# A change to a kernel

A Trainium2 kernel in raw Bass. Each change is traced through the code before it is run; then its result is given, and at the end why.

## The inputs

From the reference program:

~~~python
kernel_name = 'mk_adaln_ffn_d2_seqx_r4_6dad5e'
~~~

The reference program's inputs, by name, type and shape:

~~~text
x: float32 [8, 256, 1024]
itok_B_0_7: int32 [8]
itok_B_0_23: int32 [8]
L0_cond_W: float32 [1024, 1024]
L0_cond_Wr: float32 [8, 1024]
L0_cond_A: float32 [8, 16, 1024]
L0_cond_B: float32 [8, 1024, 16]
L0_ffn_route_w: float32 [8, 1024]
L0_ffn_A: float32 [8, 16, 1024]
L0_ffn_Bw: float32 [8, 1024, 16]
L1_cond_W: float32 [1024, 1024]
L1_cond_b: float32 [1024]
L1_cond_lora_As: float32 [32, 1024, 16]
L1_cond_lora_Bs: float32 [32, 16, 1024]
L1_ffn_W_base: float32 [1024, 1024]
L1_ffn_b_base: float32 [1024]
L1_ffn_W_router: float32 [8, 1024]
L1_ffn_A: float32 [8, 16, 1024]
L1_ffn_B: float32 [8, 1024, 16]
~~~

## The kernel

This version passes the check below. Parts that the changes do not touch are left out, as marked.

~~~python
from contextlib import ExitStack
import concourse.bass as bass
from concourse import mybir
P = 128
F32 = mybir.dt.float32
F32R = mybir.dt.float32r
U32 = mybir.dt.uint32
I32 = mybir.dt.int32
ALU = mybir.AluOpType
ACT = mybir.ActivationFunctionType
NB, TPB, K, E, R, D = 8, 2, 8, 8, 16, 1024
ER = E * R
RC = E + ER
MC = RC + D
ZC = R + RC
DW = 256
SW = (R + MC - DW) // 2
KH = K // 2
Y_OF = [(0, DW - ZC), (DW - ZC, SW), (DW - ZC + SW, SW)]
CHUNKS = [(0, DW - R), (DW - R, SW), (DW - R + SW, SW)]
def adaln_ffn(nc, xT, lang_ids, slot_ids, W0, R0, A0, B0, Bw, W1, b1, lora_As, lora_Bs, F0, F1, F2, b_base, B1, out):
    C0C = ER + E + RC
    LANG_BIAS = 5.0
# ... lines 24 to 27 left out
    with ctx:
        def sb(name, shape, dt=F32, where=None):
            return (where or ctx).enter_context(nc.sbuf_tensor(name, shape, dt))
        def twin(name, shape, where=None):
            with ExitStack() as landing:
                raw = sb(f"{name}_raw", shape, where=landing)
            return sb(name, shape, F32R, where), raw
        def sem(name):
# ... lines 36 to 41 stand in the diff
        D0lo = sb("D0lo", [P, RC], F32R)
        Ebuf = sb("Ebuf", [96, RC], F32R)
        asraw = sb("asraw", [P, K, R])
        ws_hi, ws = [sb("ws_hi0", [P, D], F32R)], [twin("ws_lo0", [P, D])]
# ... lines 46 to 48 left out
        ws_lo = [t for t, _ in ws]
        ybuf = [sb(f"ybuf{i}", [P, D]) for i in range(2)]
        x_raw0 = sb("x_raw0", [P, 2 * D])
        ident = sb("ident", [P, P])
        iota = sb("iota", [P, E])
        ids = sb("ids", [1, 2 * NB], I32)
        lang = sb("lang", [P, NB], I32)
        langf = sb("langf", [P, NB])
        bias = sb("bias", [P, NB * E])
# ... lines 58 to 60 left out
        hg, wh, wz = sb("hg", [P, ER]), sb("wh", [P, ER]), sb("wz", [P, ER])
# ... lines 62 to 65 left out
        def gate_tiles(n):
            return dict(lg=sb(f"lg{n}", [P, E]), mx=sb(f"mx{n}", [P, 8]), ix=sb(f"ix{n}", [P, 8], U32),
                        ixf=sb(f"ixf{n}", [P, 2]), ex=sb(f"ex{n}", [P, 1]), den=sb(f"den{n}", [P, 1]),
# ... lines 69 to 86 stand in the diff
            with ExitStack() as raw:
                G_raw.append(sb(f"G_raw{p}", [P, 7, 2, SW], where=raw))
            G.append(sb(f"G{p}", [P, 7, 2, SW], F32R))
        right_factors(0)
        Mdir = sb("Mdir", [P, 2, K, DW], F32R)
# ... lines 92 to 101 stand in the diff
                Wb_of[c] = [sb(f"WbThi{c}", [P, K, CHUNKS[c][1]], F32R, second),
                            *twin(f"WbTlo{c}", [P, K, CHUNKS[c][1]], second)]
        B1Thi, (B1Tlo, B1raw) = ws_hi[0], ws[0]
# ... lines 105 to 113 left out
        banks = ctx.enter_context(nc.psum_tensor("banks", [P, 8, 512], F32))
        p0, pt = banks[:, 3, :], banks[:, 4, :]
# ... lines 116 to 118 left out
        pt_h1, pt_hg, pt_wz, pt_wh = (pt[:, P * i:P * (i + 1)] for i in range(4))
        ident_ready = sem("ident_ready")
        gp_step = sem("gp_step")
# ... lines 122 to 138 stand in the diff
        acc_step = sem("acc_step")
        bias_done, brow_hi, brow_lo = sem("bias_done"), sem("brow_hi"), sem("brow_lo")
        w1_hi, w1_lo = sem("w1_hi"), sem("w1_lo")
        m_done, m_hi, m_lo = sem("m_done"), sem("m_hi"), sem("m_lo")
        g_hi, g_lo, m_kept = sem("g_hi"), sem("g_lo"), sem("m_kept")
# ... lines 144 to 148 left out
        xT_hi, xT_lo = sem("xT_hi"), sem("xT_lo")
# ... lines 150 to 156 left out
        z0_done, wh_ready, twh_done = sem("z0_done"), sem("wh_ready"), sem("twh_done")
        whT_hi, whT_lo = sem("whT_hi"), sem("whT_lo")
        x1w_done, x1_sum = sem("x1w_done"), sem("x1_sum")
        m_ident, x2_in = sem("m_ident"), [sem(f"x2_in{i}") for i in range(2)]
# ... lines 161 to 169 left out
        def rows(t, k):
            return t[:, k * P:(k + 1) * P]
# ... lines 172 to 178 left out
        def split_of(hi, lo, k):
            return rows(hi, k), rows(lo, k)
        M_BANKS = [0, 5]
        M_ROWS = [p + par * KH for p in range(KH) for par in range(2)]
        LAST = K - 2
        def m_psum(par, c):
            n = CHUNKS[c][1]
# ... lines 186 to 191 stand in the diff
            return G[p][:, which, 0, :], G[p][:, which, 1, :]
        def right_raw(p, which):
            return G_raw[p][:, which, 1, :]
        def direct(which, row):
            return Mdir[:, which, row, R:DW]
        def m_lo_at(s, step):
            return 7 * (s // 2) + 3 * (s % 2) + step if s < 4 else 11 + s
        def m_hi_at(s, step):
            return 3 * s + step if s < 4 else 9 + s
        BIAS_PARTS = [(0, 400, 0), (400, 400, 5), (800, MC - 800, 0)]
# ... lines 202 to 219 stand in the diff
            return raw[:, i * D + j * KH * P:i * D + (j + 1) * KH * P]
        def left_of(turn):
            return dict(A11=LX[turn], A21=LY[turn], A12=LZ, A22=LV,
                        S1=LY[1 - turn], S2=LX[1 - turn], S3=LY[turn], S4=LX[turn])
        A_ORDER = [("A11", 0, 0, 2), ("A21", 1, 0, 4), ("A12", 0, 1, 5), ("A22", 1, 1, 3)]
# ... lines 225 to 231 left out
            if not isinstance(n, int) or n > 0:
                eng.wait_ge(s, n)
        @block.sync
# ... lines 235 to 284 stand in the diff
                for p, src in blocks:
                    sp.dma_start(Ebuf[p:p + R, :].bitcast(F32), src[bass.ds(b * R, R), 0:RC]).then_inc(e_in, 16)
            def load_fb(b):
                for p, src in blocks:
                    sp.dma_start(Fbuf[p:p + R, :].bitcast(F32), src[bass.ds(b * R, R), RC:MC]).then_inc(f_in, 16)
            def load_as(b, guard):
                slot = sp.value_load(ids[0:1, bass.ds(NB + b, 1)], min_val=0, max_val=lora_As.shape[0] - 1)
# ... lines 292 to 294 left out
                    sp.wait_ge(as_lo, b)
                sp.dma_start(asraw[:, :, :], src).then_inc(as_in, 16)
            def load_x(b, half, raw):
# ... lines 298 to 305 stand in the diff
            sp.dma_start(fe_hi_dram[P:P + 1, :], b_acc[0:1, :]).then_inc(fe_stored, 16)
            sp.dma_start(fe_lo_dram[P:P + 1, :], b_acc[32:33, :]).then_inc(fe_stored, 16)
            sp.wait_ge(fe_stored, 64)
            sp.wait_ge(memsets_done, 2)
            load_e(0)
            for p, src in blocks[0:2]:
                sp.dma_start(Ebuf[p + R:p + R + 1, :].bitcast(F32), src[P:P + 1, 0:RC]).then_inc(e_in, 16)
            sp.wait_ge(m_done, m_count(LAST, 2))
# ... lines 314 to 316 left out
            for p, src in blocks[0:2]:
                sp.dma_start(Fbuf[p + R:p + R + 1, :].bitcast(F32), src[P:P + 1, RC:MC]).then_inc(f_in, 16)
# ... lines 319 to 363 left out
        def _(gp):
# ... lines 365 to 396 left out
            def slot(b, turn, has_a, has_n):
# ... lines 398 to 404 left out
                if has_n:
                    gp.wait_ge(wh_ready, a + 2)
# ... lines 407 to 413 left out
            slot(NB - 1, 1, False, False)
        @block.scalar
        def _(act):
# ... lines 417 to 453 stand in the diff
                act.wait_ge(landed, nth)
                for h in range(2):
                    act.activation(half_of(xs[0], h), raw_block(raw, half, h), ACT.Copy).then_inc(xT_hi, 1)
            def exp0(t):
                act.wait_ge(max0_ready, t + 1)
                act.activation(G0["ex"][:, :], G0["mx"][:, 0:1], ACT.Exp, bias=G0["mx"][:, 1:2], scale=-1.0)\
                   .then_inc(exp0_ready, 1)
# ... lines 461 to 464 left out
            def hgT_part(t):
                wait_earlier(act, z0_done, t)
                hi_half(thg_done, t + 1, hgThi[:, :], pt_hg, hgT_hi)
            def whT_part(t, half):
                wait_earlier(act, x1w_done, (t - half) * 2)
                hi_half(twh_done, t + 1, whThi[:, half * P:(half + 1) * P], pt_wh, whT_hi)
# ... lines 471 to 495 left out
            def y_c11(b):
# ... lines 497 to 499 left out
                act.activation(ybuf[0][:, y0:y0 + n], ca, ACT.Copy).then_inc(y_act, 1)
# ... lines 501 to 506 left out
            def as_part(b):
                act.wait_ge(as_in, b * 16 + 16)
                wait_earlier(act, h1_done, b * 2)
                act.activation(Mdir[:, 0, :, 0:R], asraw[:, :, :], ACT.Copy).then_inc(as_hi, 1)
            def keep_fe(c):
# ... lines 512 to 540 stand in the diff
                keep(direct(0, row), m_psum(par, 0), m_hi)
                if p == 2:
                    keep(m_raw[:, 2 * par, :], m_psum(par, 1), m_kept)
                    keep(m_raw[:, 2 * par + 1, :], m_psum(par, 2), m_kept)
                elif par == 0:
                    keep(right(p, B11)[0], m_psum(par, 1), m_hi)
                    keep(right_raw(p, T3), m_psum(par, 2), m_hi)
                    act.wait_ge(m_lo, m_lo_at(s, 3))
# ... lines 549 to 643 left out
        def _(dve):
            def lo(out_, src, hi, scale=1.0):
                return dve.scalar_tensor_tensor(out=out_, in0=src, scalar=scale, in1=hi.bitcast(F32),
                                                op0=ALU.mult, op1=ALU.subtract)
# ... lines 648 to 700 stand in the diff
            def spread(out_, h, g):
                return dve.tensor_tensor(out_.rearrange("p (e r) -> p e r", e=E), h.rearrange("p (e r) -> p e r", e=E),
                                         g[:, :].unsqueeze(2).broadcast_to([P, E, R]), ALU.mult)
            def gates0(t, b, meanwhile=None):
                dve.wait_ge(p0_done, t + 1)
                dve.tensor_tensor(G0["lg"][:, :], p0[:, ER:ER + E], bias[:, bass.ds(b * E, E)], ALU.add).then_inc(lg0_ready, 1)
                iota_there()
                dve.wait_ge(lg0_ready, t + 1)
                gates_from(G0, G0["lg"][:, :], t, g0_step, max0_ready, exp0_ready, meanwhile)
                wait_earlier(dve, thg_done, t)
                spread(hg[:, :], p0[:, 0:ER], G0["g"]).then_inc(hg_ready, 1)
# ... lines 712 to 765 left out
            def hgT_part(t):
                dve.wait_ge(hgT_hi, t + 1)
                lo(hgTlo[:, :], pt_hg, hgThi[:, :]).then_inc(hgT_lo, 1)
            def whT_part(t, half):
                dve.wait_ge(whT_hi, t + 1)
                s = slice(half * P, (half + 1) * P)
                lo(whTlo[:, s], pt_wh, whThi[:, s]).then_inc(whT_lo, 1)
# ... lines 773 to 775 left out
            def x1_add(q, g, raw, bank=x1w):
                dve.wait_ge(x1w_done, q * 4 + g + 1)
                dve.tensor_tensor(raw_quarter(raw, g), by_half(bank), raw_quarter(raw, g), ALU.add).then_inc(x1_sum, 1)
# ... lines 779 to 837 left out
            def hs_part(t, half):
# ... lines 839 to 843 left out
                lo(hs[:, 64:64 + R], zd[half][:, 0:R], hs[:, 0:R]).then_inc(hs_ready, 1)
            def as_part(b):
                dve.wait_ge(as_hi, b + 1)
                lo(Mdir[:, 1, :, 0:R], asraw[:, :, :], Mdir[:, 0, :, 0:R]).then_inc(as_lo, 1)
            def keep_fe(c):
# ... lines 849 to 879 stand in the diff
                        nth = 2 * k + n
                        dve.wait_ge(acc_step, 3 * nth + c - 1 if nth else 1)
                        dve.scalar_tensor_tensor(out=b_acc[:, c0:c0 + w], in0=Wb_of[c][n][:, k, :].bitcast(F32),
                                                 scalar=bcol[:, k:k + 1], in1=b_acc[:, c0:c0 + w],
                                                 op0=ALU.mult, op1=ALU.add).then_inc(acc_step, 1)
            def add_ident(s):
                par, row = s % 2, M_ROWS[s]
                parts = y_parts(row)
                dve.wait_ge(m_done, m_count(s, parts[-1][0]))
                for c, at, o0, n in parts:
                    diag = m_psum(par, c)[:, at:at + n]
                    ins = dve.tensor_tensor(diag, diag, ident[:, o0:o0 + n], ALU.add)
                ins.then_inc(m_ident, 1)
            def sub(out_, a, b, ready):
                return dve.tensor_tensor(out_, a, b, ALU.subtract).then_inc(ready, 1)
            def lo_right(p, which, src, ready=None):
                hi, low = right(p, which)
# ... lines 897 to 906 stand in the diff
                    dve.wait_ge(m_hi, m_hi_at(s, 2))
                    lo_right(p, B11, m_psum(par, 1), m_lo)
                    dve.wait_ge(m_hi, m_hi_at(s, 3))
                    sub(right_raw(p, T1), right_raw(p, T3), m_psum(par, 1), m_lo)
                elif p < 2:
                    dve.wait_ge(m_hi, m_hi_at(s, 3))
# ... lines 913 to 916 left out
                    dve.wait_ge(m_lo, m_lo_at(s, 3))
                    sub(right_raw(p, T4), m_psum(par, 1), right_raw(p, T2), m_lo)
# ... lines 919 to 926 stand in the diff
            as_part(0)
            for c, (c0, n, _) in enumerate(BIAS_PARTS):
# ... lines 929 to 1031 left out
        @block.tensor
        def _(pe):
            def three(out_, l, r, start, stop, **kw):
# ... lines 1035 to 1069 stand in the diff
                    ins = three(p0[:, 0:C0C], left(k), (C0hi[:, k, :], C0lo[:, k, :]),
                                k == 0, k == K - 1, skip_group_check=True)
                ins.then_inc(p0_done, 1)
            def turn_small(s, nth, dst, src, done):
                pe.wait_ge(s, nth)
                pe.transpose(dst, src, ident[:, :]).then_inc(done, 1)
            def add_lora0(t):
                pe.wait_ge(hgT_lo, t + 1)
                three(p0[:, ER + E:C0C], (hgThi[:, :], hgTlo[:, :]), (D0hi[:, :], D0lo[:, :]), False, True,
                      skip_group_check=True).then_inc(z0_done, 1)
            def ffn0(q, g, bank):
                for n in range(2):
# ... lines 1082 to 1150 stand in the diff
            m_chunk(0, 1)
            pe.wait_ge(acc_step, 1 + 6 * K)
            pe.wait_ge(gp_step, 3)
            pe.wait_ge(m_lo, m_lo_at(K - 1, 1))
            def bias_part(c):
                c0, n, _ = BIAS_PARTS[c]
                pe.matmul(bias_psum(c), ones[:, :], b_acc[:, c0:c0 + n], start=True, stop=True).then_inc(bias_done, 1)
# ... lines 1158 to 1169 left out
            def slot(b, turn, has_a, has_n, first=False):
                m, a, n, q = b * 2, b * 2 + 2, b * 2 + 4, b + 1
                left = left_of(turn)
                PRODUCTS = [("A11", B11, ca, True), ("S2", T2, cb, True), ("A22", T4, ce, True), ("S1", T1, cd, True),
# ... lines 1174 to 1322 left out
def kernel(**inputs):
# ... lines 1324 to 1331 left out
    def by_er(t):
        return t.transpose(0, 2, 1).reshape(ER, D)
    ffn1 = by_c(_np.concatenate([W_router, A1.reshape(ER, D), Wb]))
# ... lines 1335 to 1341 stand in the diff
        Bw=by_er(Bw),
        W1=W1.reshape(K, P, K, P).transpose(2, 1, 0, 3).reshape(K, P, D),
# ... lines 1344 to 1352 stand in the diff
    arrays, args = {}, []
    for name, t in laid.items():
        a = _np.ascontiguousarray(t)
        arrays[f"in_{name}_dram"] = a
        args.append(nc.dram_tensor(f"in_{name}_dram", a.shape, _mybir.dt.from_np(a.dtype), kind="ExternalInput").ap())
# ... lines 1358 to 1361 left out
~~~

## The check

Each version is built for the chip and then run in the instruction-level simulator with its race detector on. The run must end, and the outputs must be finite and agree with the reference within bounds. A version can fail by a data race, a semaphore race, a deadlock, NaN or inf, wrong values, a read of memory that it has not written, or a refusal by the build. The simulator fills memory that was never written with NaN and refuses most reads of bytes that still belong to an earlier tile. The race detector takes semaphore waits and drains, with what follows from them, as order. Queue order serves between TensorE's matmuls and transposes, except in the row-tile case below; on another engine it does not order a compute instruction's write after an earlier compute instruction's read, whatever the distance. It also counts as data races, when nothing orders them, two engines on one PSUM bank and 32-partition quadrant, reads included; two matmuls from different row tiles of one tiling mode into one bank and quadrant; and two Pool instructions in which different Q7 cores both read or both write the same 16 partitions, the cores being counted from each operand's start partition. A wait on an engine's compute instruction covers its earlier compute instructions. Most reads of SBUF or PSUM bytes last written under another tensor's name are refused, padding included.

## Change 1, to the kernel above

~~~diff
--- before.py
+++ after.py
@@ -36,6 +36,8 @@
             return ctx.enter_context(nc.semaphore(name))
         C0hi = sb("C0hi", [P, K, C0C], F32R)
         C0lo, C0raw = twin("C0lo", [P, K, C0C])
+        with ExitStack() as adapters:
+            b0hi, (b0lo, b0raw) = sb("b0hi", [P, D], F32R, adapters), twin("b0lo", [P, D], adapters)
         BwThi = sb("BwThi", [P, D], F32R)
         BwTlo, BwTraw = twin("BwTlo", [P, D])
         D0hi = sb("D0hi", [P, RC], F32R)
@@ -69,18 +71,6 @@
                         w=sb(f"w{n}", [P, 2]), ga=sb(f"ga{n}", [P, E]), gb=sb(f"gb{n}", [P, E]),
                         g=sb(f"g{n}", [P, E]))
         G0, G1, GT = gate_tiles("c"), gate_tiles("f"), gate_tiles("t")
-        with ExitStack() as first:
-            R0T, R0raw = twin("R0T", [P, K, 2 * RC], first)
-            R0Thi, R0Tlo, R0raw = R0T[:, :, 0:RC], R0T[:, :, RC:2 * RC], R0raw[:, :, RC:2 * RC]
-            b0hi, (b0lo, b0raw) = sb("b0hi", [P, D], F32R, first), twin("b0lo", [P, D], first)
-            w0s_hi, w0s = list(ws_hi), list(ws)
-            for i in range(2, K):
-                w0s_hi.append(sb(f"w0s_hi{i}", [P, D], F32R, first))
-                w0s.append(twin(f"w0s_lo{i}", [P, D], first))
-            w0s_lo, w0raw = [t for t, _ in w0s], [raw for _, raw in w0s]
-            hsum = [sb(f"c0_sum{i}", [P, 4 * RC], where=first) for i in range(2)]
-            bshi, (bslo, bsraw) = sb("bshi", [P, D], F32R, first), twin("bslo", [P, D], first)
-        xT_first = [w0s_hi[2:4], w0s_lo[2:4]]
         w1raw = x_raw1[:, D:2 * D]
         G, G_raw = [], []
         def right_factors(p):
@@ -92,10 +82,22 @@
         with ExitStack() as fe:
             fe_keep = [sb("fe_keep_hi", [P, MC], F32R, fe), sb("fe_keep_lo", [P, MC], F32R, fe)]
         with ExitStack() as fold:
-            b_acc, m_raw = sb("b_acc", [P, MC], where=fold), sb("m_raw", [P, 4, SW], where=fold)
+            b_acc = sb("b_acc", [P, MC], where=fold)
+            with ExitStack() as second_tile:
+                xT_second = [sb("xT_second_hi", [P, D], F32R, second_tile), sb("xT_second_lo", [P, D], F32R, second_tile)]
+            m_raw = sb("m_raw", [P, 4, SW], where=fold)
         slot_u = [sb(f"left{i}", [P, 2, KH * P], F32R) for i in range(3)]
         hsT = [sb(f"hsT{i}", [96, P], F32R) for i in range(2)]
+        with ExitStack() as first:
+            R0T, R0raw = twin("R0T", [P, K, 2 * RC], first)
+            R0Thi, R0Tlo, R0raw = R0T[:, :, 0:RC], R0T[:, :, RC:2 * RC], R0raw[:, :, RC:2 * RC]
+            bs_hi_t, (bs_lo_t, bs_place) = sb("bs_hi_t", [P, D], F32R, first), twin("bs_lo_t", [P, D], first)
+            with ExitStack() as landing:
+                bs_raw = sb("bs_raw", [P, D], where=landing)
+            w0s_hi, w0s = sb("w0s_hi", [P, D], F32R, first), twin("w0s_lo", [P, D], first)
         right_factors(1)
+        W0_RING = [(w0s_hi, *w0s), (ws_hi[0], *ws[0]), (ws_hi[1], *ws[1]), (bs_hi_t, bs_lo_t, bs_place)]
+        xT_first = [[w0s_hi, w0s[0]], xT_second]
         with ExitStack() as second:
             Wb_of = [None, None, None]
             for c in (1, 2, 0):
@@ -122,17 +124,17 @@
         memsets_done = sem("memsets_done")
         bias_step = sem("bias_step")
         ids_in, lang_in, bcol_in, bbase_in = sem("ids_in"), sem("lang_in"), sem("bcol_in"), sem("bbase_in")
-        r0_in, r0_hi, r0_lo = [sem(f"r0_in{i}") for i in range(2)], sem("r0_hi"), sem("r0_lo")
-        w0_half_in, w0_in = sem("w0_half_in"), [sem(f"w0_in{i}") for i in range(K)]
-        w0_hi, w0_lo, w0_used = sem("w0_hi"), sem("w0_lo"), sem("w0_used")
+        r0_in, r0_hi, r0_lo = sem("r0_in"), sem("r0_hi"), sem("r0_lo")
+        w0_in, w0_hi, w0_lo = [sem(f"w0_in{i}") for i in range(K)], sem("w0_hi"), sem("w0_lo")
+        wf_in, wf_hi, wf_lo = [sem(f"wf_in{i}") for i in range(5)], sem("wf_hi"), sem("wf_lo")
         b0_in, b0_hi, b0_lo = sem("b0_in"), sem("b0_hi"), sem("b0_lo")
         bs_in, bs_hi, bs_lo = sem("bs_in"), sem("bs_hi"), sem("bs_lo")
         a0_in, a0_hi, a0_lo = sem("a0_in"), sem("a0_hi"), sem("a0_lo")
         x0_in = [sem(f"x0_in{i}") for i in range(2)]
-        f_raw_in, f_hi, f_lo = [sem(f"f_raw_in{i}") for i in range(5)], sem("f_hi"), sem("f_lo")
+        f_raw_in, f_hi, f_lo = [sem(f"f_raw_in{i}") for i in range(11)], sem("f_hi"), sem("f_lo")
         w1_in, bw_in, bw_hi, bw_lo = sem("w1_in"), sem("bw_in"), sem("bw_hi"), sem("bw_lo")
         b1_in, b1_hi, b1_lo = sem("b1_in"), sem("b1_hi"), sem("b1_lo")
-        c0_done = sem("c0_done")
+        c0_used = sem("c0_used")
         c0_half, c0_sum, c0_hi, c0_lo = sem("c0_half"), sem("c0_sum"), sem("c0_hi"), sem("c0_lo")
         d0w_done, d0w_hi, d0w_lo = sem("d0w_done"), sem("d0w_hi"), sem("d0w_lo")
         fe_done, fe_hi, fe_lo, fe_stored = sem("fe_done"), sem("fe_hi"), sem("fe_lo"), sem("fe_stored")
@@ -186,6 +188,8 @@
             at = 512 - n if c == 0 else 0
             return banks[:, M_BANKS[par] + c, at:at + n]
         def m_count(s, c):
+            if s < 2:
+                return 2 * c + s + 1
             return 3 * s + c + 1 if s < LAST else 3 * LAST + 2 * c + s - LAST + 1
         B11, B21, B22, T1, T2, T3, T4 = range(7)
         def right(p, which):
@@ -202,18 +206,28 @@
         def bias_psum(c):
             _, n, bank = BIAS_PARTS[c]
             return banks[:, bank, 0:n]
-        c0_sums = [t[:, :].rearrange("p (k c) -> p k c", k=4) for t in hsum]
-        X1W_FIRST = [banks[:, 5, :], banks[:, 6, :], p0, pt]
-        F_PARTS = [(0, 0, K), (1, 0, KH), (1, KH, K), (2, 0, KH), (2, KH, K)]
+        C0_BANKS = [3, 5, 3, 5]
+        d0w = banks[:, 7, 0:RC]
+        def c0_sum_of(g):
+            return C0raw[:, 2 * g:2 * g + 2, ER + E:C0C]
+        def c0_pair(g, part):
+            return banks[:, C0_BANKS[g]:C0_BANKS[g] + 2, part * RC:(part + 1) * RC]
+        X1W_FIRST = [p0, pt, p0, pt]
+        WF_PARTS = [(0, 0, 2), (0, 2, 4), (1, 0, 4), (0, 4, 8), (1, 4, 8)]
+        def wf_part(i, t):
+            s, k0, k1 = WF_PARTS[i]
+            return t[s][:, k0 * P:k1 * P]
+        ws_place = [raw for _, raw in ws]
+        F_PARTS = [(0, 0, 2), (0, 2, 4), (0, 4, K), *((c, k, k + 2) for c in (1, 2) for k in range(0, K, 2))]
         def f_part(i, which):
             c, k0, k1 = F_PARTS[i]
             return Wb_of[c][which][:, k0:k1, :]
-        def r0_part(t, g):
-            return t[:, g * KH:(g + 1) * KH, :]
         def a0_part(t):
             return t[:, :, 0:RC]
-        def adapters(t, k):
-            return t[:, k::K]
+        def by_batch(t):
+            return t[:, :].rearrange("p (n k) -> p k n", k=K)
+        def k_first(t):
+            return t[:, :].rearrange("p (k n) -> p k n", k=K)
         def half_of(t, h):
             return t[:, h * KH * P:(h + 1) * KH * P]
         def raw_block(raw, i, j):
@@ -235,50 +249,61 @@
         def _(sp):
             def load(dst, src, s):
                 return sp.dma_start(dst, src).then_inc(s, 16)
-            def load_r0(g):
-                load(r0_part(R0raw, g), R0[:, g * KH:(g + 1) * KH, :], r0_in[g])
             def load_f(i):
                 c, k0, k1 = F_PARTS[i]
-                load(f_part(i, 2), (F0, F1, F2)[c][k0 // KH if c else 0], f_raw_in[i])
+                load(f_part(i, 2), (F0, F1, F2)[c][k0 // 2] if c else F0[:, k0:k1, :], f_raw_in[i])
+            def load_wf(i):
+                s, k0, k1 = WF_PARTS[i]
+                load(wf_part(i, ws_place), W1[M_ROWS[s]][:, k0 * P:k1 * P], wf_in[i])
             def load_w1(s):
                 load(w1raw, W1[M_ROWS[s]], w1_in)
-            load_r0(0)
-            for h in range(2):
-                half = slice(h * D // 2, (h + 1) * D // 2)
-                load(w0raw[0][:, half], W0[0:P, half], w0_in[0] if h else w0_half_in)
-            load(w0raw[1][:, :], W0[P:2 * P, :], w0_in[1])
-            load_r0(1)
-            for j in range(2, K):
-                load(w0raw[j][:, :], W0[j * P:(j + 1) * P, :], w0_in[j])
-            load(b0raw[:, :], B0, b0_in)
-            load(a0_part(C0raw), A0, a0_in)
-            load(x_raw0[:, 0:D], xT[0, :, 0:D], x0_in[0])
+            def load_w0(j):
+                load(W0_RING[j % 4][2][:, :], W0[j], w0_in[j])
+            load_wf(0)
             load_f(0)
+            load_f(1)
+            load_wf(1)
+            load_wf(2)
+            load_wf(3)
+            load_f(2)
+            load_wf(4)
+            for i in range(3, 11):
+                load_f(i)
             sp.wait_ge(ids_in, 32)
             for b in range(NB):
                 slot = sp.value_load(ids[0:1, NB + b:NB + b + 1], min_val=0, max_val=lora_Bs.shape[0] - 1)
-                load(bsraw[:, b * P:(b + 1) * P], lora_Bs[bass.ds(slot, 1), :, :].rearrange("s p c -> p (s c)"), bs_in)
-            load_w1(0)
-            load_f(1)
-            load_f(2)
-            load(x_raw0[:, D:2 * D], xT[0, :, D:2 * D], x0_in[1])
-            load_f(3)
-            load_f(4)
-            load(BwTraw[:, :], Bw, bw_in)
+                load(bs_raw[:, b * P:(b + 1) * P], lora_Bs[bass.ds(slot, 1), :, :].rearrange("s p c -> p (s c)"), bs_in)
+            load(R0raw, R0, r0_in)
+            load_w0(0)
+            load(b0raw[:, :], B0, b0_in)
+            load(a0_part(C0raw), A0, a0_in)
+            for half in range(2):
+                load(x_raw0[:, half * D:(half + 1) * D], xT[0, :, half * D:(half + 1) * D], x0_in[half])
+            load_w1(2)
             load(bcol[:, :], b1, bcol_in)
             load(x_raw1[:, 0:D], xT[1, :, 0:D], x2_in[0])
-            sp.wait_ge(w1_hi, 1)
-            sp.wait_ge(w1_lo, 1)
-            load_w1(1)
+            sp.wait_ge(m_done, m_count(0, 2))
+            load_w0(1)
+            sp.wait_ge(m_done, m_count(1, 2))
+            load_w0(2)
+            sp.wait_ge(fe_done, 3)
+            load_w0(3)
+            sp.wait_ge(d0w_done, 1)
+            load(BwTraw[:, :], Bw, bw_in)
+            sp.wait_ge(c0_used, 1)
+            load_w0(4)
             sp.wait_ge(fe_hi, 3)
             sp.wait_ge(fe_lo, 3)
             sp.dma_start(fe_hi_dram[0:P, :], fe_keep[0][:, :].bitcast(F32)).then_inc(fe_stored, 16)
             sp.dma_start(fe_lo_dram[0:P, :], fe_keep[1][:, :].bitcast(F32)).then_inc(fe_stored, 16)
+            for j in range(5, K):
+                sp.wait_ge(c0_used, j - 3)
+                load_w0(j)
             sp.wait_ge(acc_step, 1)
             load(b_acc[0:1, RC:MC], b_base.rearrange("(a o) -> a o", a=1), bbase_in)
-            for s in range(2, K):
-                sp.wait_ge(w1_hi, s)
-                sp.wait_ge(w1_lo, s)
+            for s in range(3, K):
+                sp.wait_ge(w1_hi, s - 2)
+                sp.wait_ge(w1_lo, s - 2)
                 load_w1(s)
             blocks = [(0, fe_hi_dram), (32, fe_lo_dram), (64, fe_hi_dram)]
             def load_e(b):
@@ -298,8 +323,8 @@
                 load(raw[:, half * D:(half + 1) * D], xT[bass.ds(b, 1), :, half * D:(half + 1) * D]
                      .rearrange("b p c -> p (b c)"), x_in[half])
             load_as(0, False)
-            sp.wait_ge(w1_hi, K)
-            sp.wait_ge(w1_lo, K)
+            sp.wait_ge(w1_hi, K - 2)
+            sp.wait_ge(w1_lo, K - 2)
             load(x_raw1[:, D:2 * D], xT[1, :, D:2 * D], x2_in[1])
             sp.wait_ge(brow_hi, 3)
             sp.wait_ge(brow_lo, 3)
@@ -417,37 +442,21 @@
             def hi_half(done, nth, dst, src, ready):
                 act.wait_ge(done, nth)
                 act.activation(dst, src, ACT.Copy).then_inc(ready, 1)
-            def r0_split(g):
-                hi_half(r0_in[g], 16, r0_part(R0Thi, g), r0_part(R0raw, g), r0_hi)
             def f_split(i):
                 hi_half(f_raw_in[i], 16, f_part(i, 0), f_part(i, 2), f_hi)
+            def wf_split(i):
+                hi_half(wf_in[i], 16, wf_part(i, ws_hi), wf_part(i, ws_place), wf_hi)
+            def w0_split(j):
+                hi, _, raw = W0_RING[j % 4]
+                hi_half(w0_in[j], 16, hi[:, :], raw[:, :], w0_hi)
             def x_first(half):
-                hi_half(x0_in[half], 16, xT_first[0][half][:, :], x_raw0[:, half * D:(half + 1) * D], xT_hi)
+                hi_half(x0_in[half], 16, xT_first[half][0][:, :], x_raw0[:, half * D:(half + 1) * D], xT_hi)
             def w1_split(s):
-                hi_half(w1_in, 16 * (s + 1), ws_hi[s % 2][:, :], w1raw, w1_hi)
-            r0_split(0)
-            for h in range(2):
-                hi_half(w0_in[0] if h else w0_half_in, 16, half_of(w0s_hi[0], h), half_of(w0raw[0], h), w0_hi)
-            hi_half(w0_in[1], 16, w0s_hi[1][:, :], w0raw[1][:, :], w0_hi)
-            r0_split(1)
-            for j in range(2, K):
-                hi_half(w0_in[j], 16, w0s_hi[j][:, :], w0raw[j][:, :], w0_hi)
-            hi_half(b0_in, 16, b0hi[:, :], b0raw[:, :], b0_hi)
+                hi_half(w1_in, 16 * (s - 1), ws_hi[s % 2][:, :], w1raw, w1_hi)
             def c0_half_part(g):
-                hi_half(c0_done, g + 1, c0_sums[g], banks[:, 4 * g:4 * g + 4, RC:2 * RC], c0_half)
+                hi_half(c0_used, 2 * g + 2, c0_sum_of(g), c0_pair(g, 1), c0_half)
             def c0_part(g):
-                hi_half(c0_sum, g + 1, C0hi[:, 4 * g:4 * g + 4, ER + E:C0C], c0_sums[g], c0_hi)
-            hi_half(a0_in, 16, a0_part(C0hi), a0_part(C0raw), a0_hi)
-            c0_half_part(0)
-            act.wait_ge(c0_done, 2)
-            x_first(0)
-            c0_half_part(1)
-            c0_part(0)
-            hi_half(bs_in, 16 * NB, bshi[:, :], bsraw[:, :], bs_hi)
-            c0_part(1)
-            f_split(0)
-            act.wait_ge(d0w_done, 1)
-            act.activation(D0hi[:, :], p0[:, 0:RC], ACT.Copy, scale=2.0).then_inc(d0w_hi, 1)
+                hi_half(c0_sum, g + 1, C0hi[:, 2 * g:2 * g + 2, ER + E:C0C], c0_sum_of(g), c0_hi)
             def xT_part(t, half, raw, landed, nth):
                 if not isinstance(t, int) or t > 2:
                     act.wait_ge(p0_done, t)
@@ -512,29 +521,75 @@
                 c0, n = CHUNKS[c]
                 act.wait_ge(fe_done, c + 1)
                 act.activation(fe_keep[0][:, c0:c0 + n], m_psum(0, c), ACT.Copy, scale=2.0).then_inc(fe_hi, 1)
-            f_split(1)
-            exp0(0)
-            w1_split(0)
-            keep_fe(0)
-            f_split(2)
-            hgT_part(0)
-            f_split(3)
-            x_first(1)
-            f_split(4)
-            whT_part(0, 0)
-            keep_fe(1)
-            hi_half(bw_in, 16, BwThi[:, :], BwTraw[:, :], bw_hi)
-            exp0(1)
-            keep_fe(2)
-            hgT_part(1)
-            w1_split(1)
-            whT_part(1, 1)
-            act.wait_ge(w1_lo, 2)
-            act.wait_ge(fe_stored, 32)
             def keep(out_, src, ready):
                 act.activation(out_, src, ACT.Copy).then_inc(ready, 1)
-            for s in range(LAST):
+            wf_split(0)
+            f_split(0)
+            f_split(1)
+            wf_split(1)
+            wf_split(2)
+            wf_split(3)
+            f_split(2)
+            wf_split(4)
+            for i in range(3, 11):
+                f_split(i)
+            hi_half(bs_in, 16 * NB, k_first(bs_hi_t), by_batch(bs_raw), bs_hi)
+            hi_half(r0_in, 16, R0Thi, R0raw, r0_hi)
+            act.wait_ge(bs_lo, 1)
+            w0_split(0)
+            hi_half(b0_in, 16, b0hi[:, :], b0raw[:, :], b0_hi)
+            hi_half(a0_in, 16, a0_part(C0hi), a0_part(C0raw), a0_hi)
+            act.wait_ge(m_ident, 1)
+            keep(direct(0, M_ROWS[0]), m_psum(0, 0), m_hi)
+            keep(right(0, B11)[0], m_psum(0, 1), m_hi)
+            act.wait_ge(m_done, m_count(0, 2))
+            keep(right_raw(0, T3), m_psum(0, 2), m_hi)
+            act.wait_ge(m_lo, m_lo_at(0, 3))
+            keep(right(0, T1)[0], right_raw(0, T1), g_hi)
+            w0_split(1)
+            act.wait_ge(m_ident, 2)
+            keep(direct(0, M_ROWS[1]), m_psum(1, 0), m_hi)
+            keep(right(0, B21)[0], m_psum(1, 1), m_hi)
+            keep(right(0, B22)[0], m_psum(1, 2), m_hi)
+            for nth, which in enumerate((T3, T2, T4)):
+                act.wait_ge(m_lo, m_lo_at(1, 2 + nth))
+                keep(right(0, which)[0], right_raw(0, which), g_hi)
+            keep_fe(0)
+            w0_split(2)
+            keep_fe(1)
+            keep_fe(2)
+            act.wait_ge(d0w_done, 1)
+            act.activation(D0hi[:, :], d0w, ACT.Copy, scale=2.0).then_inc(d0w_hi, 1)
+            w0_split(3)
+            c0_half_part(0)
+            w0_split(4)
+            c0_part(0)
+            w0_split(5)
+            c0_half_part(1)
+            w0_split(6)
+            c0_part(1)
+            w0_split(7)
+            x_first(0)
+            c0_half_part(2)
+            w1_split(2)
+            c0_part(2)
+            c0_half_part(3)
+            c0_part(3)
+            act.wait_ge(c0_used, K - 1)
+            w1_split(3)
+            hi_half(bw_in, 16, BwThi[:, :], BwTraw[:, :], bw_hi)
+            act.wait_ge(fe_stored, 32)
+            x_first(1)
+            exp0(0)
+            hgT_part(0)
+            for s in range(2, LAST):
                 par, row, p = s % 2, M_ROWS[s], s // 2
+                if s == 3:
+                    whT_part(0, 0)
+                    exp0(1)
+                    hgT_part(1)
+                if s == 4:
+                    whT_part(1, 1)
                 act.wait_ge(m_ident, s + 1)
                 act.wait_ge(m_done, m_count(s, 2))
                 w1_split(s + 2)
@@ -648,53 +703,39 @@
             def lo_in(hi_ready, nth, low, raw, hi, ready, scale=1.0):
                 dve.wait_ge(hi_ready, nth)
                 lo(low, raw, hi, scale).then_inc(ready, 1)
-            def r0_split(g):
-                lo_in(r0_hi, g + 1, r0_part(R0Tlo, g), r0_part(R0raw, g), r0_part(R0Thi, g), r0_lo)
             def f_split(i):
                 lo_in(f_hi, i + 1, f_part(i, 1), f_part(i, 2), f_part(i, 0), f_lo)
+            def wf_split(i):
+                lo_in(wf_hi, i + 1, wf_part(i, ws_lo), wf_part(i, ws_place), wf_part(i, ws_hi), wf_lo)
+            def w0_split(j):
+                hi, low, raw = W0_RING[j % 4]
+                lo_in(w0_hi, j + 1, low[:, :], raw[:, :], hi[:, :], w0_lo)
             def x_first(half):
                 dve.wait_ge(xT_hi, half + 1)
-                lo(xT_first[1][half][:, :], x_raw0[:, half * D:(half + 1) * D], xT_first[0][half][:, :]).then_inc(xT_lo, 1)
+                lo(xT_first[half][1][:, :], x_raw0[:, half * D:(half + 1) * D], xT_first[half][0][:, :]).then_inc(xT_lo, 1)
             def w1_split(s):
-                dve.wait_ge(w1_hi, s + 1)
+                dve.wait_ge(w1_hi, s - 1)
                 lo(ws_lo[s % 2][:, :], w1raw, ws_hi[s % 2][:, :]).then_inc(w1_lo, 1)
             dve.memset(hs[:, :].bitcast(F32), 0.0).then_inc(bias_step, 1)
             dve.memset(Ebuf[:, :].bitcast(F32), 0.0).then_inc(memsets_done, 1)
             dve.wait_ge(bias_step, 1)
             dve.memset(hs[:, R:R + 1].bitcast(F32), 1.0).then_inc(memsets_done, 1)
             dve.memset(hs[:, 32 + R:32 + R + 1].bitcast(F32), 1.0).then_inc(bias_step, 1)
-            r0_split(0)
-            for h in range(2):
-                lo_in(w0_hi, h + 1, half_of(w0s_lo[0], h), half_of(w0raw[0], h), half_of(w0s_hi[0], h), w0_lo)
-            lo_in(w0_hi, 3, w0s_lo[1][:, :], w0raw[1][:, :], w0s_hi[1][:, :], w0_lo)
-            dve.wait_ge(lang_in, 16)
-            dve.tensor_copy(langf[:, :], lang[:, :]).then_inc(bias_step, 1)
-            dve.wait_ge(bias_step, 3)
-            dve.wait_ge(gp_step, 2)
-            for b in range(NB):
-                dve.tensor_scalar(bias[:, b * E:(b + 1) * E], iota[:, :], langf[:, b:b + 1], LANG_BIAS,
-                                  ALU.is_equal, ALU.mult).then_inc(bias_step, 1)
-            r0_split(1)
-            for j in range(2, K):
-                lo_in(w0_hi, j + 2, w0s_lo[j][:, :], w0raw[j][:, :], w0s_hi[j][:, :], w0_lo)
-            lo_in(b0_hi, 1, b0lo[:, :], b0raw[:, :], b0hi[:, :], b0_lo)
             def c0_add(g):
                 dve.wait_ge(c0_half, g + 1)
-                dve.tensor_tensor(c0_sums[g], banks[:, 4 * g:4 * g + 4, 0:RC], c0_sums[g], ALU.add).then_inc(c0_sum, 1)
-            def c0_rest(g):
-                dve.wait_ge(c0_hi, g + 1)
-                at = slice(4 * g, 4 * g + 4)
-                lo(C0lo[:, at, ER + E:C0C], c0_sums[g], C0hi[:, at, ER + E:C0C]).then_inc(c0_lo, 1)
-            lo_in(a0_hi, 1, a0_part(C0lo), a0_part(C0raw), a0_part(C0hi), a0_lo)
-            c0_add(0)
-            x_first(0)
-            c0_add(1)
-            c0_rest(0)
-            lo_in(bs_hi, 1, bslo[:, :], bsraw[:, :], bshi[:, :], bs_lo)
-            c0_rest(1)
-            f_split(0)
-            dve.wait_ge(d0w_hi, 1)
-            lo(D0lo[:, :], p0[:, 0:RC], D0hi[:, :], 2.0).then_inc(d0w_lo, 1)
+                dve.tensor_tensor(c0_sum_of(g), c0_pair(g, 0), c0_sum_of(g), ALU.add).then_inc(c0_sum, 1)
+            def c0_part(g):
+                k = slice(2 * g, 2 * g + 2)
+                lo_in(c0_hi, g + 1, C0lo[:, k, ER + E:C0C], c0_sum_of(g), C0hi[:, k, ER + E:C0C], c0_lo)
+            def language_bias():
+                dve.wait_ge(lang_in, 16)
+                dve.tensor_copy(langf[:, :], lang[:, :]).then_inc(bias_step, 1)
+                dve.wait_ge(bias_step, 3)
+                dve.wait_ge(gp_step, 2)
+                for b in range(NB):
+                    dve.tensor_scalar(bias[:, b * E:(b + 1) * E], iota[:, :], langf[:, b:b + 1], LANG_BIAS,
+                                      ALU.is_equal, ALU.mult).then_inc(bias_step, 1)
+                dve.wait_ge(bias_step, 3 + NB)
             G_STEPS = 8
             def iota_there():
                 dve.wait_ge(gp_step, 2)
@@ -849,31 +890,6 @@
                 c0, n = CHUNKS[c]
                 dve.wait_ge(fe_hi, c + 1)
                 lo(fe_keep[1][:, c0:c0 + n], m_psum(0, c), fe_keep[0][:, c0:c0 + n], 2.0).then_inc(fe_lo, 1)
-            dve.wait_ge(bias_step, 3 + NB)
-            gates0(0, 0, lambda: f_split(1))
-            w1_split(0)
-            keep_fe(0)
-            f_split(2)
-            hgT_part(0)
-            f_split(3)
-            top1(0)
-            x_first(1)
-            f_split(4)
-            whT_part(0, 0)
-            keep_fe(1)
-            lo_in(bw_hi, 1, BwTlo[:, :], BwTraw[:, :], BwThi[:, :], bw_lo)
-            gates0(1, 0)
-            keep_fe(2)
-            hgT_part(1)
-            top1(1)
-            w1_split(1)
-            whT_part(1, 1)
-            dve.wait_ge(fe_stored, 32)
-            dve.memset(b_acc[:, :], 0.0).then_inc(acc_step, 1)
-            for g in range(4):
-                x1_add(0, g, x_raw0, X1W_FIRST[g])
-            dve.wait_ge(bcol_in, 16)
-            dve.wait_ge(bbase_in, 16)
             def b_times(k):
                 for n in range(2):
                     for c, (c0, w) in enumerate(CHUNKS):
@@ -897,10 +913,11 @@
                 ins = lo(low, src, hi)
                 if ready:
                     ins.then_inc(ready, 1)
-            for s in range(LAST):
+            def fold_rows(s):
                 par, row, p = s % 2, M_ROWS[s], s // 2
                 add_ident(s)
-                w1_split(s + 2)
+                if s > 1:
+                    w1_split(s + 2)
                 dve.wait_ge(m_hi, m_hi_at(s, 1))
                 lo(direct(1, row), m_psum(par, 0), direct(0, row)).then_inc(m_lo, 1)
                 if p < 2 and par == 0:
@@ -919,8 +936,76 @@
                     for nth, which in enumerate((T1, T3, T2, T4)):
                         dve.wait_ge(g_hi, 4 * p + nth + 1)
                         lo_right(p, which, right_raw(p, which), g_lo)
-                for k in ((s,), (4, 5), (6, 7))[max(0, s - 3)]:
-                    b_times(k)
+            wf_split(0)
+            f_split(0)
+            f_split(1)
+            wf_split(1)
+            wf_split(2)
+            wf_split(3)
+            f_split(2)
+            wf_split(4)
+            for i in range(3, 11):
+                f_split(i)
+            lo_in(bs_hi, 1, k_first(bs_lo_t), by_batch(bs_raw), k_first(bs_hi_t), bs_lo)
+            lo_in(r0_hi, 1, R0Tlo, R0raw, R0Thi, r0_lo)
+            w0_split(0)
+            lo_in(b0_hi, 1, b0lo[:, :], b0raw[:, :], b0hi[:, :], b0_lo)
+            lo_in(a0_hi, 1, a0_part(C0lo), a0_part(C0raw), a0_part(C0hi), a0_lo)
+            fold_rows(0)
+            w0_split(1)
+            fold_rows(1)
+            keep_fe(0)
+            w0_split(2)
+            language_bias()
+            keep_fe(1)
+            keep_fe(2)
+            dve.wait_ge(d0w_hi, 1)
+            lo(D0lo[:, :], d0w, D0hi[:, :], 2.0).then_inc(d0w_lo, 1)
+            w0_split(3)
+            c0_add(0)
+            w0_split(4)
+            c0_part(0)
+            w0_split(5)
+            c0_add(1)
+            w0_split(6)
+            c0_part(1)
+            w0_split(7)
+            x_first(0)
+            c0_add(2)
+            w1_split(2)
+            c0_part(2)
+            c0_add(3)
+            c0_part(3)
+            dve.wait_ge(fe_stored, 32)
+            dve.memset(b_acc[:, :], 0.0).then_inc(acc_step, 1)
+            w1_split(3)
+            lo_in(bw_hi, 1, BwTlo[:, :], BwTraw[:, :], BwThi[:, :], bw_lo)
+            x_first(1)
+            gates0(0, 0)
+            hgT_part(0)
+            dve.wait_ge(bcol_in, 16)
+            dve.wait_ge(bbase_in, 16)
+            b_times(0)
+            top1(0)
+            fold_rows(2)
+            whT_part(0, 0)
+            gates0(1, 0)
+            hgT_part(1)
+            b_times(1)
+            top1(1)
+            fold_rows(3)
+            whT_part(1, 1)
+            for g in range(2):
+                x1_add(0, g, x_raw0, X1W_FIRST[g])
+            b_times(2)
+            fold_rows(4)
+            for g in range(2, 4):
+                x1_add(0, g, x_raw0, X1W_FIRST[g])
+            for k in range(3, 6):
+                b_times(k)
+            fold_rows(5)
+            for k in range(6, K):
+                b_times(k)
             for s in (LAST, K - 1):
                 dve.wait_ge(m_hi, m_hi_at(s, 1))
                 lo(direct(1, M_ROWS[s]), m_psum(s % 2, 0), direct(0, M_ROWS[s])).then_inc(m_lo, 1)
@@ -1035,35 +1120,6 @@
                 pe.matmul(out_, l[0], r[0], start=start, stop=False, **kw)
                 pe.matmul(out_, l[0], r[1], start=False, stop=False, **kw)
                 return pe.matmul(out_, l[1], r[0], start=False, stop=stop, **kw)
-            def c0_step(j, k):
-                for n, w in enumerate(split_of(w0s_hi[j], w0s_lo[j], k)):
-                    ins = pe.matmul(banks[:, k, 0:2 * RC], w, R0T[:, j, :], start=j == 0 and n == 0,
-                                    stop=j == K - 1 and n == 1)
-                return ins
-            pe.wait_ge(ident_ready, 1)
-            for _ in range(10):
-                pe.matmul(pt[:, 0:P], ident[:, :], ident[:, :], start=True, stop=True, skip_group_check=True)
-            pe.wait_ge(r0_lo, 1)
-            for j in range(K - 2):
-                if j == KH:
-                    pe.wait_ge(r0_lo, 2)
-                pe.wait_ge(w0_lo, j + 2 if j else 1)
-                for k in range(K):
-                    if j == 0 and k == KH:
-                        pe.wait_ge(w0_lo, 2)
-                    ins = c0_step(j, k)
-                ins.then_inc(w0_used, 1)
-            for half in range(2):
-                for j in (K - 2, K - 1):
-                    pe.wait_ge(w0_lo, j + 2)
-                    for k in range(half * KH, half * KH + KH):
-                        ins = c0_step(j, k)
-                ins.then_inc(c0_done, 1)
-            pe.wait_ge(b0_lo, 1)
-            pe.wait_ge(c0_sum, 1)
-            for j in range(K):
-                ins = three(p0[:, 0:RC], split_of(b0hi, b0lo, j), (R0Thi[:, j, :], R0Tlo[:, j, :]), j == 0, j == K - 1)
-            ins.then_inc(d0w_done, 1)
             def small0(t, left, landed):
                 pe.wait_ge(xT_lo, landed)
                 for k in range(K):
@@ -1082,69 +1138,101 @@
                     ins = three(bank[:, n * 2 * P:(n + 1) * 2 * P], split_of(BwThi, BwTlo, 2 * g + n),
                                 (whThi[:, :], whTlo[:, :]), n == 0, n == 1, skip_group_check=True)
                 ins.then_inc(x1w_done, 1)
-            def fe_steps(s0, s1):
-                for step in range(s0, s1):
-                    c, k = step // K, step % K
-                    c0, n = CHUNKS[c]
-                    ins = three(m_psum(0, c), (adapters(bshi, k), adapters(bslo, k)),
-                                (Wb_of[c][0][:, k, :], Wb_of[c][1][:, k, :]), k == 0, k == K - 1)
-                    if k == K - 1:
-                        ins.then_inc(fe_done, 1)
-            def first_tile(half):
-                return lambda k: (rows(xT_first[0][half], k), rows(xT_first[1][half], k))
-            def m_chunk(par, c, between=None):
-                for k in range(K):
-                    if between and k == KH:
-                        between()
+            def first_tile(t):
+                return lambda k: (rows(xT_first[t][0], k), rows(xT_first[t][1], k))
+            def m_steps(par, c, k0, k1):
+                for k in range(k0, k1):
                     ins = three(m_psum(par, c), split_of(ws_hi[par], ws_lo[par], k),
                                 (Wb_of[c][0][:, k, :], Wb_of[c][1][:, k, :]), k == 0, k == K - 1)
-                ins.then_inc(m_done, 1)
+                if k1 == K:
+                    ins.then_inc(m_done, 1)
+            def m_chunk(par, c):
+                m_steps(par, c, 0, K)
+            pe.wait_ge(wf_lo, 1)
+            pe.wait_ge(f_lo, 1)
+            m_steps(0, 0, 0, 2)
+            pe.wait_ge(f_lo, 2)
+            pe.wait_ge(wf_lo, 2)
+            m_steps(0, 0, 2, 4)
+            pe.wait_ge(wf_lo, 3)
+            m_steps(1, 0, 0, 4)
+            pe.wait_ge(wf_lo, 4)
+            pe.wait_ge(f_lo, 3)
+            m_steps(0, 0, 4, K)
+            pe.wait_ge(wf_lo, 5)
+            m_steps(1, 0, 4, K)
+            for k in range(0, K, 2):
+                pe.wait_ge(f_lo, 4 + k // 2)
+                for par in range(2):
+                    m_steps(par, 1, k, k + 2)
+            for k in range(0, K, 2):
+                pe.wait_ge(f_lo, 8 + k // 2)
+                m_steps(0, 2, k, k + 2)
+            m_chunk(1, 2)
+            pe.wait_ge(bs_lo, 1)
+            pe.wait_ge(m_lo, m_lo_at(0, 1))
+            for c in range(3):
+                if c == 1:
+                    pe.wait_ge(m_lo, m_lo_at(0, 3))
+                for k in range(K):
+                    ins = three(m_psum(0, c), split_of(bs_hi_t, bs_lo_t, k),
+                                (Wb_of[c][0][:, k, :], Wb_of[c][1][:, k, :]), k == 0, k == K - 1)
+                ins.then_inc(fe_done, 1)
+            pe.wait_ge(b0_lo, 1)
+            pe.wait_ge(r0_lo, 1)
+            pe.wait_ge(m_lo, m_lo_at(1, 4))
+            for j in range(K):
+                ins = three(d0w, split_of(b0hi, b0lo, j), (R0Thi[:, j, :], R0Tlo[:, j, :]), j == 0, j == K - 1)
+            ins.then_inc(d0w_done, 1)
+            for k in range(K):
+                pe.wait_ge(w0_lo, k + 1)
+                if k in (4, 6):
+                    pe.wait_ge(c0_sum, k // 2 - 1)
+                for j in range(K):
+                    for n, w in enumerate(split_of(W0_RING[k % 4][0], W0_RING[k % 4][1], j)):
+                        ins = pe.matmul(banks[:, C0_BANKS[k // 2] + k % 2, 0:2 * RC], w, R0T[:, j, :],
+                                        start=j == 0 and n == 0, stop=j == K - 1 and n == 1)
+                ins.then_inc(c0_used, 1)
+            pe.wait_ge(w1_lo, 1)
+            pe.wait_ge(fe_lo, 3)
+            m_chunk(0, 0)
             pe.wait_ge(a0_lo, 1)
-            pe.wait_ge(c0_lo, 2)
+            pe.wait_ge(c0_lo, 4)
             pe.wait_ge(d0w_lo, 1)
             small0(0, first_tile(0), 1)
-            pe.wait_ge(bs_lo, 1)
-            pe.wait_ge(f_lo, 1)
-            fe_steps(0, K)
-            pe.wait_ge(f_lo, 2)
-            fe_steps(K, 12)
-            pe.wait_ge(w1_lo, 1)
-            pe.wait_ge(fe_lo, 1)
-            m_chunk(0, 0)
+            m_chunk(0, 1)
+            pe.wait_ge(ident_ready, 1)
             turn_small(hg_ready, 1, pt_hg, hg[:, :], thg_done)
-            pe.wait_ge(f_lo, 3)
-            fe_steps(12, 2 * K)
+            m_chunk(0, 2)
             add_lora0(0)
-            pe.wait_ge(f_lo, 4)
-            fe_steps(2 * K, 20)
+            pe.wait_ge(w1_lo, 2)
+            m_chunk(1, 0)
             turn_small(wh_ready, 1, pt_wh, wh[:, :], twh_done)
             small0(1, first_tile(1), 2)
-            pe.wait_ge(f_lo, 5)
-            fe_steps(20, 3 * K)
-            pe.wait_ge(fe_lo, 2)
-            m_chunk(0, 1)
+            m_chunk(1, 1)
             turn_small(hg_ready, 2, pt_hg, hg[:, :], thg_done)
-            pe.wait_ge(fe_lo, 3)
-            m_chunk(0, 2, lambda: add_lora0(1))
-            turn_small(wh_ready, 2, pt_wh, wh[:, :], twh_done)
-            pe.wait_ge(bw_lo, 1)
-            pe.wait_ge(whT_lo, 2)
-            for g in range(4):
-                ffn0(0, g, X1W_FIRST[g])
-            pe.wait_ge(w1_lo, 2)
-            for c in range(3):
-                if c < 2:
-                    pe.wait_ge(x1_sum, 1 + c)
-                m_chunk(1, c)
-            for s in range(2, LAST):
-                pe.wait_ge(w1_lo, s + 1)
+            m_chunk(1, 2)
+            add_lora0(1)
+            for s in range(4, LAST):
+                pe.wait_ge(w1_lo, s - 1)
                 pe.wait_ge(m_lo, m_lo_at(s - 2, 1))
                 m_chunk(s % 2, 0)
+                if s == 4:
+                    turn_small(wh_ready, 2, pt_wh, wh[:, :], twh_done)
                 pe.wait_ge(m_lo, m_lo_at(s - 2, 3 + s % 2))
                 m_chunk(s % 2, 1)
+                if s == 4:
+                    pe.wait_ge(bw_lo, 1)
+                    pe.wait_ge(whT_lo, 2)
+                    ffn0(0, 0, X1W_FIRST[0])
+                    ffn0(0, 1, X1W_FIRST[1])
                 m_chunk(s % 2, 2)
+                if s == 4:
+                    for g in range(2, 4):
+                        pe.wait_ge(x1_sum, g - 1)
+                        ffn0(0, g, X1W_FIRST[g])
             for s in (LAST, K - 1):
-                pe.wait_ge(w1_lo, s + 1)
+                pe.wait_ge(w1_lo, s - 1)
                 pe.wait_ge(m_lo, m_lo_at(s - 2, 1))
                 m_chunk(s % 2, 0)
             pe.wait_ge(m_kept, 2)
@@ -1335,7 +1423,7 @@
     f0, f1, f2 = (ffn1[:, :, c0:c0 + n] for c0, n in CHUNKS)
     laid = dict(
         xT=x.reshape(NB, TPB, P, K, P).transpose(0, 4, 1, 3, 2).reshape(NB, P, TPB * D),
-        lang_ids=lang_ids, slot_ids=slot_ids, W0=W0,
+        lang_ids=lang_ids, slot_ids=slot_ids, W0=W0.reshape(K, P, K, P).transpose(2, 1, 0, 3).reshape(K, P, D),
         R0=by_c(_np.concatenate([route_w, A0f.reshape(ER, D)])),
         A0=by_c(_np.concatenate([A0c.reshape(ER, D), Wr0])),
         B0=B0.reshape(E, K, P, R).transpose(2, 1, 0, 3).reshape(P, D),
@@ -1344,9 +1432,9 @@
         b1=b1.reshape(K, P).T,
         lora_As=lora_As.reshape(-1, K, P, R).transpose(0, 2, 1, 3).reshape(-1, P, K * R),
         lora_Bs=lora_Bs.reshape(-1, R, K, P).transpose(0, 3, 1, 2).reshape(-1, P, R * K),
-        F0=f0[None],
-        F1=_np.stack([f1[:, 0:KH], f1[:, KH:K]]),
-        F2=_np.stack([f2[:, 0:KH], f2[:, KH:K]]),
+        F0=f0,
+        F1=_np.stack([f1[:, k:k + 2] for k in range(0, K, 2)]),
+        F2=_np.stack([f2[:, k:k + 2] for k in range(0, K, 2)]),
         b_base=b_base,
         B1=by_er(B1))
     nc = _bacc.Bacc("TRN2", target_bir_lowering=False, num_devices=1, dynamic_dma_scratch_size=2048)
~~~

### Trace

1. Hunks in order.
- Allocation: `b0hi/b0lo` move under `BwThi/BwTlo`. The old `first` block is removed. `xT_second` is placed beside `b_acc`, before `m_raw`. A new `first` block (R0T, bs tiles, one W0 pair) sits before `right_factors(1)`. `W0_RING` has four slots, and `xT_first[0]` becomes `[w0s_hi, w0s[0]]`.
- Semaphores: `wf_*` and `c0_used` are added, `f_raw_in` grows to 11, and `w0_used` and `c0_done` go.
- `m_count` gains a case for s<2. `C0_BANKS` is [3,5,3,5], `d0w` is bank 7, and `X1W_FIRST` uses banks 3 and 4.
- SP: new load order, W0 loads guarded by `m_done`, `fe_done`, `d0w_done` and `c0_used`.
- ACT and DVE: rows 0 and 1 are folded first, then fe, d0w, c0 and first-tile work.
- PE: the warm-up and its `pe.wait_ge(ident_ready, 1)` are removed from the start. The wait returns before the first `turn_small`.
- Host: W0, F0, F1 and F2 are laid out anew.

2. Space. RC=136, MC=1160, SW=460. The new `first` holds 8704 + 4·4096 = 25088 bytes. G1 over it needs 7·2·460·4 = 25760, so `first` fits inside G1's range. `bs_raw` takes the address later given to `w0s_hi`. ACT's `act.wait_ge(bs_lo, 1)` before `w0_split(0)` covers DVE's read, which itself followed ACT's.

3. `m_count`. PE increments `m_done` in the order (0,c0)=1, (1,c0)=2, (0,c1)=3, (1,c1)=4, (0,c2)=5, (1,c2)=6. The formula `2*c+s+1` gives the same values. Row s=2 then gives 7, 8, 9. The counts agree.

4. PSUM reuse. fe chunk 0 in bank 0 waits for `m_lo` 1. Chunk 1 waits for `m_lo_at(0,3)`=3, after DVE's T1 subtraction and ACT's read of bank 2. d0w in bank 7 waits for `m_lo_at(1,4)`=7. DVE reached that after `m_hi` 6, so ACT's reads of banks 5 to 7 are finished. C0 block 4 returns to bank 3 after `c0_sum` 1, block 6 to bank 5 after `c0_sum` 2. `small0(0)` writes bank 3 after `c0_lo` 4. These accesses are ordered.

5. ident at the first fold. Who orders its write before DVE's read? `add_ident(0)` waits only for `m_done`, then runs `dve.tensor_tensor(diag, diag, ident[:, o0:o0 + n], ALU.add)`. Formerly PE waited for `ident_ready` before its first matmul, so `m_done` carried that order to DVE. Now PE begins with `wf_lo` and `f_lo`, and `pe.wait_ge(ident_ready, 1)` stands after `m_chunk(0, 1)` of row 2.

6. Can another chain carry it? Before `fold_rows(0)` DVE waits for `bias_step`, `wf_hi`, `f_hi`, `bs_hi`, `r0_hi`, `w0_hi`, `b0_hi` and `a0_hi`. The only `gp_step` wait there, in `language_bias()`, follows `fold_rows(1)`. The `wf`, `f`, `r0`, `b0` and `a0` chains lead to SP loads. SP's one earlier wait, `ids_in` 32, concerns the id loads. The instruction that writes ident and increments `ident_ready` is left out. Neither the printed DVE start nor the changed ACT start writes ident, and a dedicated semaphore existed. On the printed lines the read of ident has lost its order against another engine's write, unless the unseen id load is itself ordered after that write.

7. W0 ring. Slot 0 holds j=0 and 4, slot 1 holds 1 and 5, slot 2 holds 2 and 6, slot 3 holds 3 and 7. `load_w0(4)` waits for `c0_used` 1, and loads 5, 6, 7 wait for 2, 3, 4. `load_w0(1)` waits for `m_done` 5, `load_w0(2)` for 6, and `load_w0(3)` for `fe_done` 3. Each raw load follows the last reader of its slot.

8. Slot 0's next user is `x_first(0)`. ACT writes `xT_first[0][0]`, which is `w0s_hi`, after `x0_in[0]`, an early load. Is PE's block k=4 finished? PE reads `W0_RING[0]` for k=4 and then makes `c0_used` 5. ACT's earlier waits are `c0_half_part(1)` for `c0_used` 4, `c0_part(1)` for `c0_sum` 2 (which follows from 4), and `w0_split(7)` for `w0_in[7]`, whose SP guard is `c0_used` 7-3=4. The wait for 6 is in `c0_half_part(2)`, one instruction after `x_first(0)`.

9. So nothing makes ACT wait for `c0_used` 5. The ACT write to `w0s_hi` and PE's reads of the same bytes for k=4 are unordered. DVE's `x_first(0)` writes `w0s[0]` after `xT_hi` 1 and has the same gap, since its own related waits, `c0_half` 2 among them, also stop at 4. The delay of load 7 makes an overlap less likely in time, yet it is no order. This race needs no unseen line.

10. Neighbours of that write. `w1_split(2)` overwrites slot 1 after `c0_used` 6, which covers k=5. `w1_split(3)` overwrites slot 2 after `act.wait_ge(c0_used, K - 1)`=7, which covers k=6. Both are closed; only slot 0 lacks its guard.

11. `xT_second` lies at bytes 4640 to 12832 of the shared range and overlaps `fe_keep_lo`. ACT waits for `fe_stored` 32 before `x_first(1)`. `m_raw` is written over it only from s=4 on, after `m_done` for row 4, and PE ran `small0(1)` before that. `load(BwTraw...)` waits for `d0w_done`, so b0 is no longer in use.

12. Deadlock. SP waits for `fe_hi` 3 before loads 5 to 7; ACT and DVE finish `keep_fe` without those loads. `acc_step` 1 comes after `fe_stored` 32 and needs no W1 row beyond 2. PE's wait for `w1_lo` 2 needs row 3, loaded after `w1_hi` 1 and `w1_lo` 1. No cycle appears.

13. Weighing. No build refusal, deadlock or wrong count was found. Two orders are missing: ident before `add_ident(0)`, met first, and PE's block 4 before ACT and DVE write the first x tile, certain from printed lines. The detector counts semaphore waits rather than timing, so the forecast is a data race.

Verdict before the run: it fails with a data race (chance of passing: 4 in 100).

### Result

The version failed with a data race.

~~~text
RaceCondition: Single-core race (core 0)
READ(ident) without proper synchronization with prior op WRITE(ident) which is Pool instruction #7, but this READ is only synchronized with Pool instructions through #5.
Prior Instruction I-560 :  PL TensorScalarAffineSelect out=[dt.float32@ident_set:[[128, 128], [1, 128]]] in=[R[Pool_val_1065353216_561], dt.float32@ident_set:[[128, 128], [1, 128]]] base=0 pattern=[[-1, 128]] channel_multiplier=1 compare_op=AluOpType.not_equal fill_value=nan  update:S[ident_ready]++1
Current Instruction I-1548 : DVE TensorTensor wait:S[m_done]>=3 out=[dt.float32@banks_set+408:[[4096, 128], [1, 104]]] in=[dt.float32@banks_set+408:[[4096, 128], [1, 104]], dt.float32@ident_set:[[128, 128], [1, 104]]] op=AluOpType.add 
~~~

## Trying a fix

Step 5 found this: DVE I-1548, behind only `m_done` 3, reads `ident`, written by Pool #7 (I-560); DVE is synchronized through Pool #5. DVE must wait for `ident_ready` 1 before `fold_rows(0)`. Step 9's race is mended too: ACT must wait for `c0_used` 5 before `x_first(0)`.

~~~diff
--- before.py
+++ after.py
@@ -570,4 +570,5 @@
             c0_part(1)
             w0_split(7)
+            act.wait_ge(c0_used, 5)
             x_first(0)
             c0_half_part(2)
@@ -952,4 +953,5 @@
             lo_in(b0_hi, 1, b0lo[:, :], b0raw[:, :], b0hi[:, :], b0_lo)
             lo_in(a0_hi, 1, a0_part(C0lo), a0_part(C0raw), a0_part(C0hi), a0_lo)
+            dve.wait_ge(ident_ready, 1)
             fold_rows(0)
             w0_split(1)
~~~

The DVE wait names the increment of the Pool write itself. The ACT wait covers PE's block 4, and `xT_hi` 1 carries it to DVE's write of `w0s[0]`. Block 4 needs only `w0_lo` 5 and `c0_sum` 1, both supplied before either engine's `x_first(0)`, so no cycle arises. No tile or count changes. The remaining risk is a third fault resting on left-out lines, such as a first write to `hsT` over `xT_second`. Chance of passing: 84 in 100.

The patched version passed the check.

The patched version passed, which confirms the two waits together; it was not run on a chip. The first cures the reported race. The second closes the gap of step 9, but no run tested it alone. No part of the change is given up: DVE and ACT each gain one wait. For `ident`, a PE wait before `m_steps(0, 0, 0, 2)` would also serve, since `m_done` carries it to DVE.

## Why change 1 failed

The deciding rule is that a read on one engine needs a chain of order from the other engine's write. It comes from the check's text, which takes semaphore waits and drains, with what follows from them, as order. Before the change PE's first instruction, `pe.wait_ge(ident_ready, 1)`, supplied such a chain, and `m_done` carried it to DVE.

On a chip the hazard may also be real: the Trainium skill's architecture page says engines run independently and synchronize only through semaphores. Pool probably finishes long before the read, so wrong data may be rare (not run), but none of DVE's waits proves it.

The trace in hindsight. The forecast of a data race was right. Step 5 decided it by following the removed `ident_ready` wait to the read in `add_ident(0)`. Step 6 rested on left-out Pool lines for the writer of `ident` and kept open a possible order through the id load. The message settles both: Pool #7 writes it, and DVE's other waits reach only #5.

Steps 8 and 9 named a second race, on `w0s_hi`, which the message does not show. The patched version adds a wait for it as well, so the run does not tell whether that race alone would have failed the check.

To carry over. When a change removes or delays one engine's semaphore wait, list the reads and writes, on any engine, that got their order through it, and check that each still has a path from the conflicting access on the other engine. When a ring slot is reused for other data, check that the new write is ordered after the slot's last reads, by a wait of its own or by a chain of waits.
